# A change to a kernel

A Trainium2 kernel in raw Bass. Each change is traced through the code before it is run; then its result is given, and at the end why.

## The inputs

From the reference program:

~~~python
kernel_name = 'mk_xattn_ffn_d1_seqx_r4_1bff6b'
~~~

The reference program's inputs, by name, type and shape:

~~~text
x: float32 [4, 512, 512]
ctx_2048: float32 [4, 512, 512]
L0_xattn_Wq: float32 [512, 512]
L0_xattn_Wk: float32 [512, 512]
L0_xattn_Wv: float32 [512, 512]
L0_ffn_Wr: float32 [512, 7]
L0_ffn_br: float32 [7]
L0_ffn_gate_bias: float32 [7]
L0_ffn_Wup: float32 [7, 512, 512]
L0_ffn_bup: float32 [7, 512]
L0_ffn_Wgate: float32 [7, 512, 512]
L0_ffn_bgate: float32 [7, 512]
L0_ffn_Wdown: float32 [7, 512, 512]
L0_ffn_bdown: float32 [7, 512]
L0_ffn_Wsu: float32 [512, 512]
L0_ffn_bsu: float32 [512]
L0_ffn_Wsg: float32 [512, 512]
L0_ffn_bsg: float32 [512]
L0_ffn_Wsd: float32 [512, 512]
L0_ffn_bsd: float32 [512]
~~~

## The kernel

This version passes the check below. Parts that the changes do not touch are left out, as marked.

~~~python
from contextlib import ExitStack
import concourse.bass as bass
from concourse import mybir
FP32 = mybir.dt.float32
FP32R = mybir.dt.float32r
ALU = mybir.AluOpType
ACT = mybir.ActivationFunctionType
AX = mybir.AxisListType
P = 128
class Tally:
    def __init__(self, sem):
        self.sem, self.const, self.turns = sem, 0, 0
    def next(self, by=1):
        self.const += by
        return self.now()
    def now(self, less=0):
        return self.turns + (self.const - less)
    def past(self, n):
        return not isinstance(self.turns, int) or self.const > n
def moe_layer(nc, x, ctx_t, wq_t, wkv_t, w_all, b_up_gate, b_down, w_router, b_router, gate_bias, xn_dram, y_dram,
              out):
    TOKENS, D = x.shape
    BATCH = ctx_t.shape[0]
    SEQ = TOKENS // BATCH
    CTX = ctx_t.shape[2]
    DC = D // P
    HD = 16
    TILES = TOKENS // P
    BT = SEQ // P
    MT = CTX // P
    GROUPS = DC
    GH = P // HD
    PAIRS = GH // 2
    ER = w_router.shape[2]
    LN_EPS, RMS_EPS = 1e-5, 1e-6
    with ExitStack() as ctx:
        att = ExitStack()
        def sb(name, shape, dt=FP32):
            return ctx.enter_context(nc.sbuf_tensor(name, shape, dt))
        def ps(name, shape):
            return att.enter_context(nc.psum_tensor(name, shape, FP32))
        def sem(name):
            return ctx.enter_context(nc.semaphore(name))
        x_sb = sb("x_sb", [P, TILES, D])
        ident = sb("ident", [P, P])
        ident_r = sb("ident_r", [P, P], FP32R)
        w_raw = sb("w_raw", [P, 3, DC, D])
        raw_loaded = [sem(f"raw_loaded{m}") for m in range(3)]
        stats = sb("stats", [P, 6])
        power = sb("power", [P, 2 * 8])
        mean_sq = sb("mean_sq", [P, 3, 2 * 8])
        rsqrt = sb("rsqrt", [P, 3, 2 * 8])
        gate = sb("gate", [P, TILES, ER])
        wr = sb("wr", [P, DC, ER])
        brt, gbt = sb("brt", [P, ER]), sb("gbt", [P, ER])
        mv2 = sb("mv2", [P, BT, 2])
        def asb(name, shape, dt=FP32):
            return att.enter_context(nc.sbuf_tensor(name, shape, dt))
        mv = asb("mv", [P, TILES, 2])
        rstd = asb("rstd", [P, TILES])
        wq = asb("wq", [P, DC, D])
        wkv = w_raw[:, 1:].rearrange("p m c n -> p (m c n)").rearrange("p (c g n) -> p c g n", c=DC, n=2 * P)
        wkv_hi, wkv_lo = (asb(n, [P, DC, GROUPS, 2 * P], FP32R) for n in ("wkv_hi", "wkv_lo"))
        ctx_sb = asb("ctx_sb", [P, DC, CTX])
        ctx_hi, ctx_lo = (asb(n, [P, DC, CTX], FP32R) for n in ("ctx_hi", "ctx_lo"))
        xn_t = asb("xn_t", [P, DC, SEQ])
        xn = asb("xn", [P, 2, D])
        raw = asb("raw", [P, 2, 2 * GH, HD])
        sq = asb("sq", [P, 2 * GH, HD])
        qn = asb("qn", [P, 2, 2 * GH, HD])
        split = asb("split", [P, 2, 2, GH, 4, HD])
        q_stack = asb("q_stack", [P, 2, PAIRS, SEQ], FP32R)
        k_stack = asb("k_stack", [P, 2, PAIRS, CTX], FP32R)
        v_sb = asb("v_sb", [P, 2, MT, GH, 2 * HD])
        probs = asb("probs", [P, 2, 4, SEQ])
        o_sb = asb("o_sb", [P, SEQ])
        o_n = asb("o_n", [P, BT, 4, HD])
        rec = asb("rec", [P, BT, 4])
        xt2 = asb("xt2", [P, 2, DC, P])
        zeros = asb("zeros", [P, 1, D])
        scores = ps("scores", [P, 2, 2, SEQ])
        o_ps = ps("o_ps", [P, SEQ])
        pj = ps("pj", [P, 512])
        tr = ps("tr", [P, 2, 512])
        w_first, w_rest = sem("w_first"), sem("w_rest")
        r_loaded = sem("r_loaded")
        n2_ready = sem("n2_ready")
        n2_stored = [sem("n2_stored0"), sem("n2_stored1")]
        x_first = sem("x_first")
        x_rest = sem("x_rest")
        ctx_loaded = sem("ctx_loaded")
        high_done, wkv_split, ctx_split = sem("high_done"), sem("wkv_split"), sem("ctx_split")
        ones_set = sem("ones_set")
        ident_zero = sem("ident_zero")
        zeros_set, y_filled = sem("zeros_set"), sem("y_filled")
        ident_set = sem("ident_set")
        xn_ready = sem("xn_ready")
        tr_ready = sem("tr_ready")
        tr_free = sem("tr_free")
        k_free = sem("k_free")
        pj_ready = sem("pj_ready")
        pj_free = sem("pj_free")
        split_ready = sem("split_ready")
        sc_ready = sem("sc_ready")
        p_ready = sem("p_ready")
        pv_done = sem("pv_done")
        o_ready = sem("o_ready")
        o_evac = sem("o_evac")
        dve_step = sem("dve_step")
        mean_ready = sem("mean_ready")
        power_set = sem("power_set")
        rsqrt_ready = sem("rsqrt_ready")
        passed = sem("passed")
        block = att.enter_context(nc.Block())
        def bcast(v, n):
            return v.rearrange("(a n) -> a n", a=1).to_broadcast([P, n])
        def loop_over_batches(engine, tallies, turn):
            with engine.Fori(1, BATCH) as r:
                before = [t.const for t in tallies]
                per_turn = [TURN[t.sem.name] for t in tallies]
                for t, n in zip(tallies, per_turn):
                    t.turns = (r - 1) * n
                turn(r)
            for t, n, was in zip(tallies, per_turn, before):
                assert t.const - was == n, (t.sem.name, t.const - was)
                t.turns = 0
                t.const += n * (BATCH - 2)
        transposed = BT + 4 * (2 * BT + 2) + 2 * BT
        k_stacks = 4 * BT
        TURN = {"xn_ready": BT, "n2_ready": BT, "tr_ready": transposed, "tr_free": transposed - k_stacks, "k_free": k_stacks,
                "pj_ready": 4 * BT, "pj_free": 4 * BT, "split_ready": 4 * BT, "sc_ready": 4 * 16,
                "p_ready": 4 * 16, "pv_done": 4 * 8, "o_ready": 8, "o_evac": 8,
                "dve_step": 8 * 2 + 16 * 5 + 2 * BT + BT,
                "rsqrt_ready": 4 * BT + 1}
        PROJECTIONS = {0: 0, 1: 1, 2: 2, 3: 3}
        SPLITS = {2: 0, 3: 1, 5: 3}
        LATE_SPLITS = {3: 2}
        STACKS = {3: 0, 4: 1, 5: 2, 6: 3}
        def bank_order(k, s, first=False, last=False, ln2=None):
            new_batch, i = k == GROUPS - 1 and not last, 8 * k + s - ROUTER_STEP
            return (["x", "x"] * (new_batch and s == 0) + ["q", "k"] * (not last and s in STACKS)
                    + ["x"] * (new_batch and s + 2 < BT) + ["out"] * (s == 6 or (s == 2 and not first))
                    + ["x2"] * (ln2 is not None and 0 <= i < BT) + ["gates"] * (ln2 is not None and 0 < i <= BT))
        ROUTER_STEP = 8 + 7
        @block.gpsimd
        def _(pool):
            nc.gpsimd.memset(ident[:], 0.0).then_inc(ident_zero, 1)
            nc.gpsimd.memset(zeros[:], 0.0).then_inc(zeros_set, 1)
            nc.gpsimd.memset(v_sb[:, :, :, :, HD:], 1.0).then_inc(ones_set, 1)
            pool.wait_ge(ident_zero, 1)
            nc.gpsimd.affine_select(out=ident[:], in_=ident[:], compare_op=ALU.not_equal, fill=1.0, base=0,
                                    pattern=[[-1, P]], channel_multiplier=1).then_inc(ident_set, 1)
            pool.wait_ge(ident_set, 1)
            nc.gpsimd.tensor_copy(ident_r[:], ident[:]).then_inc(ident_set, 1)
            nc.gpsimd.memset(power[:], -0.5).then_inc(power_set, 1)
            pool.wait_ge(power_set, 1)
            def root(n, half, width=2 * GH):
                pool.wait_ge(mean_ready, n + 1)
                nc.gpsimd.tensor_tensor(rsqrt[:, half, 0:width], mean_sq[:, half, 0:width], power[:, 0:width],
                                        ALU.pow).then_inc(rsqrt_ready, 1)
            root(0, 0, BT)
            with pool.Fori(0, GROUPS * BT // 2) as i:
                root(i * 2 + 1, 0)
                root(i * 2 + 2, 1)
            root(GROUPS * BT + 1, 0, TILES - BT)
            per_turn = GROUPS * BT + 1
            with pool.Fori(0, BATCH - 1) as r:
                for n in range(per_turn):
                    at = r * per_turn + (GROUPS * BT + 2 + n)
                    if n < 2 * BT:
                        root(at, n % 2)
                    elif n == 2 * BT:
                        root(at, 2, BT)
                    else:
                        root(at, (n - 1) % 2)
        @block.sync
        def _(sp):
            x_v = x.rearrange("(t p) d -> p t d", p=P)
            sp.dma_start(x_sb[:, 0:BT, :], x_v[:, 0:BT, :]).then_inc(x_first, 16)
            wq_v = wq_t.rearrange("(c p) n -> p c n", p=P)
            wkv_v = wkv_t.rearrange("(c p) (g n) -> p c g n", p=P, n=2 * P)
            sp.dma_start(wq[:, :, 0:P], wq_v[:, :, 0:P]).then_inc(w_first, 16)
            sp.dma_start(wkv[:, :, 0], wkv_v[:, :, 0]).then_inc(w_first, 16)
            sp.dma_start(ctx_sb[:], ctx_t[0, :, :].rearrange("(c p) m -> p c m", p=P)).then_inc(ctx_loaded, 16)
            sp.dma_start(wq[:, :, P:], wq_v[:, :, P:]).then_inc(w_rest, 16)
            sp.dma_start(wkv[:, :, 1:], wkv_v[:, :, 1:]).then_inc(w_rest, 16)
            sp.dma_start(wr[:], w_router).then_inc(r_loaded, 16)
            sp.dma_start(brt[:], bcast(b_router, ER)).then_inc(r_loaded, 16)
            sp.dma_start(gbt[:], bcast(gate_bias, ER)).then_inc(r_loaded, 16)
            sp.dma_start(x_sb[:, BT:, :], x_v[:, BT:, :]).then_inc(x_rest, 16)
            sp.dma_start(w_raw[:, 0], w_all[0, :, 0]).then_inc(raw_loaded[0], 16)
            sp.wait_ge(zeros_set, 1)
            fill = y_dram[2 * TOKENS:, :].rearrange("(s p) d -> p s d", p=P)
            sp.dma_start(fill, zeros[:].to_broadcast([P, fill.shape[1], D])).then_inc(y_filled, 16)
            sp.wait_ge(wkv_split, GROUPS)
            for m in range(1, 3):
                sp.dma_start(w_raw[:, m], w_all[0, :, m]).then_inc(raw_loaded[m], 16)
            with sp.Fori(1, BATCH) as b:
                sp.wait_ge(ctx_split, b * BT)
                sp.dma_start(ctx_sb[:], ctx_t[bass.ds(b, 1), :, :].rearrange("a (c p) m -> p (a c) m", p=P))\
                  .then_inc(ctx_loaded, 16)
                for t in range(BT):
                    sp.wait_ge(n2_ready, (b - 1) * BT + (t + 1))
                    sp.dma_start(xn_dram.rearrange("(t p) d -> p t d", p=P)[:, bass.ds((b - 1) * BT + t, 1), :],
                                 xn[:, t % 2:t % 2 + 1, :]).then_inc(n2_stored[t % 2], 16)
            sp.wait_ge(y_filled, 16)
            for par in range(2):
                sp.wait_ge(n2_stored[par], 16 * (TILES - BT) // 2)
        @block.tensor
        def _(pe):
            xn_r, trr, trf, kf = Tally(xn_ready), Tally(tr_ready), Tally(tr_free), Tally(k_free)
            pjr, spl = Tally(pj_ready), Tally(split_ready)
            scr, pvd, orr = Tally(sc_ready), Tally(pv_done), Tally(o_ready)
            n2r = Tally(n2_ready)
            tallies = [xn_r, trr, trf, kf, pjr, spl, scr, pvd, orr, n2r]
            readers = []
            in_xn_t, in_xt2 = {}, {}
            def take_bank(reader):
                if len(readers) >= 2:
                    before = readers[-2]
                    pe.wait_ge(before.sem, before.now(int(readers[-1] is before)))
                readers.append(reader)
                reader.next()
                trr.next()
            def transposes(sources, rounded=False, reader=None):
                take_bank(reader or trf)
                for i, src in enumerate(sources):
                    at = tr[:, trr.const % 2, i * P:(i + 1) * P]
                    if rounded:
                        last = nc.tensor.transpose(at.bitcast(FP32R), src.bitcast(FP32R), ident_r[:])
                    else:
                        last = nc.tensor.transpose(at, src, ident[:])
                last.then_inc(tr_ready, 1)
            def norm_transposes(t):
                pe.wait_ge(xn_ready, xn_r.next())
                transposes([xn[:, t % 2, c * P:(c + 1) * P] for c in range(DC)])
                in_xn_t[t] = trf.now()
            def project(g, t, batch):
                if batch is not None:
                    pe.wait_ge(ctx_split, batch * BT + (t + 1))
                    pe.wait_ge(tr_free, in_xn_t[t])
                pjr.next()
                if pjr.past(1):
                    pe.wait_ge(pj_free, pjr.now(1))
                for c in range(DC):
                    nc.tensor.matmul(pj[:, 0:P], xn_t[:, c, t * P:(t + 1) * P], wq[:, c, g * P:(g + 1) * P],
                                     start=(c == 0), stop=(c == DC - 1))
                for c in range(DC):
                    for rows, w in ((ctx_hi, wkv_hi), (ctx_hi, wkv_lo), (ctx_lo, wkv_hi)):
                        last = nc.tensor.matmul(pj[:, P:3 * P], rows[:, c, t * P:(t + 1) * P], w[:, c, g, :],
                                                start=(c == 0 and rows is ctx_hi and w is wkv_hi),
                                                stop=(c == DC - 1 and rows is ctx_lo))
                last.then_inc(pj_ready, 1)
            def stack_transposes(t):
                pe.wait_ge(split_ready, spl.next())
                for qk in range(2):
                    rows = split[:, t % 2, qk].rearrange("p h s d -> p (h s d)")
                    transposes([rows[:, i * P:(i + 1) * P] for i in range(PAIRS)], rounded=True,
                               reader=kf if qk else trf)
            def score(par, s):
                g4, mt = divmod(s, MT)
                for a in range(2):
                    scr.next()
                    if scr.past(2):
                        pe.wait_ge(p_ready, scr.now(2))
                    hp = g4 * 2 + a
                    for i in range(2):
                        rows = slice(64 * i, 64 * i + 64)
                        last = nc.tensor.matmul(scores[:, a, i, :], k_stack[rows, par, hp, mt * P:(mt + 1) * P],
                                                q_stack[rows, par, hp, :], start=True, stop=True)
                    last.then_inc(sc_ready, 1)
            def weigh(par, s, behind):
                g4, mt = divmod(s, MT)
                pe.wait_ge(p_ready, scr.now(behind))
                if mt == 0:
                    if orr.past(0):
                        pe.wait_ge(o_evac, orr.now())
                for j in range(4):
                    last = nc.tensor.matmul(o_ps[32 * j:32 * j + 32, :], v_sb[:, par, mt, 4 * g4 + j, :],
                                            probs[:, s % 2, j, :], start=(mt == 0), stop=(mt == MT - 1))
                pvd.next()
                last.then_inc(pv_done, 1)
                if mt == MT - 1:
                    orr.next()
            def out_transposes():
                pe.wait_ge(o_evac, orr.now())
                transposes([o_sb[:, t * P:(t + 1) * P] for t in range(BT)])
            def norm2_transposes(i):
                pe.wait_ge(n2_ready, n2r.next())
                transposes([xn[:, i % 2, c * P:(c + 1) * P] for c in range(DC)])
                in_xt2[i] = trf.now()
            def gates(i):
                take_bank(trf)
                pe.wait_ge(tr_free, in_xt2[i])
                for c in range(DC):
                    last = nc.tensor.matmul(tr[:, trr.const % 2, 0:ER], xt2[:, i % 2, c, :], wr[:, c, :],
                                            start=(c == 0), stop=(c == DC - 1))
                last.then_inc(tr_ready, 1)
            def unit(k, batch, first=False, last=False, ln2=None):
                par, nxt = k % 2, (k + 1) % GROUPS
                new_batch = k == GROUPS - 1 and not last
                for s in range(8):
                    if s == 0:
                        pe.wait_ge(tr_free, trf.now())
                        pe.wait_ge(k_free, kf.now())
                    score(par, s)
                    if new_batch and s == 0:
                        norm_transposes(0)
                        norm_transposes(1)
                    if not last and s in STACKS:
                        stack_transposes(STACKS[s])
                    if first and s == 0:
                        pe.wait_ge(wkv_split, 2)
                    if not last and s in PROJECTIONS:
                        project(nxt, PROJECTIONS[s], batch + 1 if new_batch else None)
                    if s:
                        weigh(par, s - 1, 2)
                    elif not first:
                        weigh(1 - par, 7, 2)
                    if new_batch and s + 2 < BT:
                        norm_transposes(s + 2)
                    if s == 6 or (s == 2 and not first):
                        out_transposes()
                    i = 8 * k + s - ROUTER_STEP
                    if ln2 is not None and 0 <= i < BT:
                        norm2_transposes(i)
                    if ln2 is not None and 0 < i <= BT:
                        gates(i - 1)
            pe.wait_ge(ident_set, 2)
            pe.wait_ge(ones_set, 1)
            norm_transposes(0)
            norm_transposes(1)
            pe.wait_ge(w_first, 32)
            pe.wait_ge(wkv_split, 1)
            project(0, 0, 0)
            norm_transposes(2)
            norm_transposes(3)
            project(0, 1, 0)
            project(0, 2, 0)
            stack_transposes(0)
            project(0, 3, 0)
            for t in range(1, BT):
                stack_transposes(t)
            pe.wait_ge(w_rest, 32)
            unit(0, 0, first=True)
            pe.wait_ge(wkv_split, GROUPS)
            unit(1, 0)
            unit(2, 0)
            pe.wait_ge(r_loaded, 48)
            def turn(r):
                unit(3, r - 1)
                for k in range(3):
                    unit(k, r, ln2=r - 1)
            loop_over_batches(pe, tallies, turn)
            unit(3, BATCH - 1, last=True)
            weigh(1, 7, 0)
            out_transposes()
        @block.scalar
        def _(act):
            scr, steps, trr = Tally(sc_ready), Tally(pv_done), Tally(tr_ready)
            def group_out():
                act.wait_ge(pv_done, steps.now())
                nc.scalar.copy(o_sb[:], o_ps[:]).then_inc(o_evac, 1)
            def k_stack_out(par, t):
                act.wait_ge(tr_ready, trr.now())
                src = tr[:, trr.const % 2, :].rearrange("p (a b) -> p a b", b=P)
                nc.scalar.copy(k_stack[:, par, :, t * P:(t + 1) * P], src).then_inc(k_free, 1)
            def unit(k, first=False, last=False, ln2=None):
                for s in range(8):
                    for a in range(2):
                        act.wait_ge(sc_ready, scr.next())
                        if a == 0 and steps.past(1):
                            act.wait_ge(pv_done, steps.now(1))
                        nc.scalar.activation(probs[:, s % 2, 2 * a:2 * a + 2, :], scores[:, a], ACT.Exp,
                                             scale=float(HD) ** 0.5).then_inc(p_ready, 1)
                    for what in bank_order(k, s, first, last, ln2):
                        trr.next()
                        if what == "k":
                            k_stack_out(1 - k % 2, STACKS[s])
                    if s == 4 or (s == 0 and not first):
                        group_out()
                    steps.next()
            act.wait_ge(w_first, 32)
            nc.scalar.copy(wkv_hi[:, :, 0], wkv[:, :, 0]).then_inc(high_done, 1)
            act.wait_ge(ctx_loaded, 16)
            nc.scalar.copy(ctx_hi[:], ctx_sb[:]).then_inc(high_done, 1)
            act.wait_ge(w_rest, 32)
            for g in range(1, GROUPS):
                nc.scalar.copy(wkv_hi[:, :, g], wkv[:, :, g]).then_inc(high_done, 1)
            trr.next(BT)
            for t in range(BT):
                trr.next(2)
                k_stack_out(0, t)
            for k in range(3):
                unit(k, first=(k == 0))
            def turn(r):
                unit(3)
                for k in range(3):
                    unit(k, ln2=r - 1)
            loop_over_batches(act, [scr, steps, trr], turn)
            unit(3, last=True)
            group_out()
        @block.vector
        def _(dve):
            trr, trf, pjr, step = Tally(tr_ready), Tally(tr_free), Tally(pj_ready), Tally(dve_step)
            rsq = Tally(rsqrt_ready)
            tallies = [trr, trf, pjr, step, rsq]
            def done(ins):
                ins.then_inc(dve_step, 1)
                dve.wait_ge(dve_step, step.next())
            def root():
                dve.wait_ge(rsqrt_ready, rsq.next())
            def stat(t):
                done(nc.vector.bn_stats(stats[:], x_sb[:, t, :]))
                done(nc.vector.bn_aggr(mv[:, t, :], stats[:]))
            def wkv_low(g):
                dve.wait_ge(high_done, g + 1 if g == 0 else g + 2)
                nc.vector.tensor_tensor(wkv_lo[:, :, g], wkv[:, :, g], wkv_hi[:, :, g].bitcast(FP32), ALU.subtract)\
                  .then_inc(wkv_split, 1)
            def ctx_low(t):
                cols = slice(t * P, (t + 1) * P)
                nc.vector.tensor_tensor(ctx_lo[:, :, cols], ctx_sb[:, :, cols], ctx_hi[:, :, cols].bitcast(FP32),
                                        ALU.subtract).then_inc(ctx_split, 1)
            def split_context(batch, t):
                dve.wait_ge(ctx_loaded, batch * 16 + 16)
                cols = slice(t * P, (t + 1) * P)
                done(nc.vector.tensor_copy(ctx_hi[:, :, cols], ctx_sb[:, :, cols]))
                ctx_low(t)
            def ask_deviations(tiles):
                n = tiles.stop - tiles.start
                nc.vector.tensor_scalar(mean_sq[:, 0, 0:n], mv[:, tiles, 1], LN_EPS, None, ALU.add)\
                  .then_inc(mean_ready, 1)
            def deviations(tiles):
                root()
                done(nc.vector.tensor_copy(rstd[:, tiles], rsqrt[:, 0, 0:tiles.stop - tiles.start]))
            def norm(batch, t):
                tile = batch * BT + t
                nc.vector.tensor_scalar(xn[:, t % 2, :], x_sb[:, tile, :], mv[:, tile, 0:1], rstd[:, tile:tile + 1]
                                        if isinstance(tile, int) else rstd[:, bass.ds(tile, 1)],
                                        ALU.subtract, ALU.mult).then_inc(xn_ready, 1)
            def evacuate(dst):
                dve.wait_ge(tr_ready, trr.next())
                src = tr[:, trr.const % 2, :].rearrange("p (a b) -> p a b", b=P)
                nc.vector.tensor_copy(dst, src).then_inc(tr_free, 1)
                trf.next()
            def norm_out(t):
                evacuate(xn_t[:, :, t * P:(t + 1) * P])
            def project_out(par, t):
                dve.wait_ge(pj_ready, pjr.next())
                done(nc.vector.tensor_copy(raw[:, t % 2], pj[:, 0:2 * P].rearrange("p (h d) -> p h d", d=HD)))
                done(nc.vector.tensor_tensor(sq[:], raw[:, t % 2], raw[:, t % 2], ALU.mult))
                sums = mean_sq[:, t % 2]
                done(nc.vector.tensor_reduce(sums, sq[:], axis=AX.X, op=ALU.add))
                nc.vector.tensor_scalar(sums, sums, HD * RMS_EPS, None, ALU.add).then_inc(mean_ready, 1)
                nc.vector.tensor_copy(v_sb[:, par, t, :, 0:HD], pj[:, 2 * P:3 * P].rearrange(
                    "p (h d) -> p h d", d=HD)).then_inc(pj_free, 1)
            def split_out(t):
                root()
                done(nc.vector.tensor_tensor(qn[:, t % 2], raw[:, t % 2], rsqrt[:, t % 2].unsqueeze(2)
                                             .to_broadcast([P, 2 * GH, HD]), ALU.mult))
                q, k = split[:, t % 2, 0], split[:, t % 2, 1]
                twice = [P, GH, 2, HD]
                q_in = qn[:, t % 2, 0:GH, :].unsqueeze(2).to_broadcast(twice)
                k_in = qn[:, t % 2, GH:, :].unsqueeze(2).to_broadcast(twice)
                nc.vector.tensor_copy(q[:, :, 0:2, :].bitcast(FP32R), q_in)
                done(nc.vector.tensor_copy(k[:, :, 0:4:2, :].bitcast(FP32R), k_in))
                nc.vector.tensor_tensor(q[:, :, 2:4, :].bitcast(FP32R), q_in, q[:, :, 0:2, :], ALU.subtract)
                nc.vector.tensor_tensor(k[:, :, 1:4:2, :].bitcast(FP32R), k_in, k[:, :, 0:4:2, :], ALU.subtract)\
                  .then_inc(split_ready, 1)
            def stacks_out(par, t):
                evacuate(q_stack[:, par, :, t * P:(t + 1) * P])
                trr.next()
            def finalize(batch, g, g4):
                dve.wait_ge(tr_ready, trr.next())
                o_t = tr[:, trr.const % 2, :].rearrange("p (t h d) -> p t h d", t=BT, d=2 * HD)
                done(nc.vector.reciprocal(rec[:], o_t[:, :, :, HD]))
                nc.vector.tensor_tensor(o_n[:], o_t[:, :, :, 0:HD],
                                        rec[:].unsqueeze(3).to_broadcast([P, BT, 4, HD]), ALU.mult)\
                  .then_inc(tr_free, 1)
                dve.wait_ge(tr_free, trf.next())
                cols = g * P + g4 * 4 * HD
                xs = x_sb[:, bass.ds(batch * BT, BT), cols:cols + 4 * HD]
                done(nc.vector.tensor_tensor(xs, xs, o_n[:].rearrange("p t h d -> p t (h d)"), ALU.add))
            def second_norm(k, s, batch):
                if k == 0 and s == 7:
                    for t in range(BT):
                        done(nc.vector.bn_stats(stats[:], x_sb[:, bass.ds(batch * BT + t, 1), :]
                                                .rearrange("p a d -> p (a d)")))
                        dve.sem_inc(passed)
                        done(nc.vector.bn_aggr(mv2[:, t, :], stats[:]))
                if k == 0 and s == 7:
                    nc.vector.tensor_scalar(mean_sq[:, 2, 0:BT], mv2[:, :, 1], LN_EPS, None, ALU.add)\
                      .then_inc(mean_ready, 1)
                if k == 1 and s == 1:
                    root()
                    for t in range(2):
                        norm2(batch, t)
                t = 8 * k + s - ROUTER_STEP
                if 0 <= t < BT:
                    evacuate(xt2[:, t % 2])
                    if t + 2 < BT:
                        dve.wait_ge(n2_stored[t % 2], batch * (16 * BT // 2) + 16)
                        norm2(batch, t + 2)
                if 0 < t <= BT:
                    gates_out(batch, t - 1)
            def norm2(batch, t):
                nc.vector.tensor_scalar(xn[:, t % 2, :], x_sb[:, bass.ds(batch * BT + t, 1), :]
                                        .rearrange("p a d -> p (a d)"), mv2[:, t, 0:1], rsqrt[:, 2, t:t + 1],
                                        ALU.subtract, ALU.mult).then_inc(n2_ready, 1)
            def gates_out(batch, t):
                dve.wait_ge(tr_ready, trr.next())
                nc.vector.tensor_tensor(gate[:, bass.ds(batch * BT + t, 1), :],
                                        tr[:, trr.const % 2, 0:ER].unsqueeze(1), brt[:].unsqueeze(1), ALU.add)\
                  .then_inc(tr_free, 1)
                trf.next()
            def unit(k, batch, first=False, last=False, between=None, ln2=None):
                par = k % 2
                new_batch = k == GROUPS - 1 and not last
                before = (batch, k - 1) if k else (batch - 1, GROUPS - 1)
                for s in range(8):
                    if new_batch and s == 0:
                        if not isinstance(batch, int):
                            for par2 in range(2):
                                dve.wait_ge(n2_stored[par2], batch * (16 * BT // 2))
                        norm(batch + 1, 0)
                        norm(batch + 1, 1)
                    if new_batch and s == 0:
                        split_context(batch + 1, 0)
                        for t in range(2):
                            norm_out(t)
                            norm(batch + 1, t + 2)
                    if not last and s in STACKS:
                        stacks_out(1 - par, STACKS[s])
                    if not last and s in SPLITS:
                        split_out(SPLITS[s])
                    if new_batch and s + 1 < BT:
                        split_context(batch + 1, s + 1)
                    if not last and s in PROJECTIONS:
                        project_out(1 - par, PROJECTIONS[s])
                    if new_batch and s + 2 < BT:
                        norm_out(s + 2)
                    if s == 2 and not first:
                        finalize(*before, 1)
                    if s == 6:
                        finalize(batch, k, 0)
                    if not last and s in LATE_SPLITS:
                        split_out(LATE_SPLITS[s])
                    if ln2 is not None:
                        second_norm(k, s, ln2)
                    if between:
                        between(s)
            nc.vector.memset(mean_sq[:], 1.0)
            dve.wait_ge(x_first, 16)
            for t in range(BT):
                stat(t)
            ask_deviations(slice(0, BT))
            wkv_low(0)
            deviations(slice(0, BT))
            norm(0, 0)
            norm(0, 1)
            dve.wait_ge(high_done, 2)
            ctx_low(0)
            ctx_low(1)
            for t in range(2):
                norm_out(t)
                norm(0, t + 2)
            project_out(0, 0)
            norm_out(2)
            norm_out(3)
            ctx_low(2)
            ctx_low(3)
            project_out(0, 1)
            split_out(0)
            project_out(0, 2)
            stacks_out(0, 0)
            split_out(1)
            project_out(0, 3)
            stacks_out(0, 1)
            for t in range(2, BT):
                split_out(t)
                stacks_out(0, t)
            wkv_low(1)
            STATS = [{2: 1, 7: 2}, {0: 1, 1: 1, 2: 1, 7: 2}, {0: 1, 1: 1, 2: 2}]
            others, seen = slice(BT, TILES), [BT]
            def behind(k, s):
                if k == 0 and s < 2:
                    wkv_low(2 + s)
                if k == 0 and s == 2:
                    dve.wait_ge(x_rest, 16)
                for _ in range(STATS[k].get(s, 0)):
                    stat(seen[0])
                    seen[0] += 1
                if k == 2 and s == 3:
                    ask_deviations(others)
                if k == 2 and s == 7:
                    deviations(others)
            for k in range(3):
                unit(k, 0, first=(k == 0), between=lambda s: behind(k, s))
            assert seen[0] == TILES
            def turn(r):
                unit(3, r - 1)
                for k in range(3):
                    unit(k, r, ln2=r - 1)
            loop_over_batches(dve, tallies, turn)
            unit(3, BATCH - 1, last=True)
            finalize(BATCH - 1, GROUPS - 1, 1)
        att.close()
        TS = 2 * P
        NS = TOKENS // TS
        NA = 5
        NB = NS - NA
        MOST = 2 * TOKENS // TS + ER
        COLS = 2 * (MOST + NB)
        PART = (2 * TILES + 2 * NB) // 2
        RUNS = [(0, PART), (PART, 2 * TILES), (2 * TILES + 2 * NA, 3 * TILES)]
        FP16, INT32 = mybir.dt.float16, mybir.dt.int32
        w_sb = sb("w_sb", [P, 2, 2, 3, DC, D], FP32R)
        b_ug = sb("b_ug", [P, 2, 2, DC])
        bd = sb("bd", [P, 2, D])
        xg = sb("xg", [P, 2, D])
        x_hi, x_lo = sb("x_hi", [P, DC, TS], FP32R), sb("x_lo", [P, DC, TS], FP32R)
        u_hi, u_lo = sb("u_hi", [P, DC, TS], FP32R), sb("u_lo", [P, DC, TS], FP32R)
        s_sb, g_sb = sb("s_sb", [P, DC, TS]), sb("g_sb", [P, DC, TS])
        g_hi, g_lo = sb("g_hi", [P, DC, TS], FP32R), sb("g_lo", [P, DC, TS], FP32R)
        y_sb = sb("y_sb", [P, 2, D])
        whole = [P, TILES, ER]
        biased, key = sb("biased", whole), sb("key", whole)
        picked = sb("picked", [P, TILES + 1, ER])
        hot = sb("hot", [P, 2, TILES, ER])
        order, top = sb("order", [P, ER]), sb("top", [P, TILES])
        prob = sb("prob", [P, 2, TILES])
        before = sb("before", [P, P])
        ones = sb("ones", [P, P])
        prefix = sb("prefix", [P, TILES + 1, ER])
        tiles_i, tiles_f = sb("tiles_i", [P, ER], INT32), sb("tiles_f", [P, ER])
        start_f, start_i = sb("start_f", [P, ER + 1]), sb("start_i", [P, ER + 1], INT32)
        pos_f, pos_i = sb("pos_f", [P, 3, TILES]), sb("pos_i", [P, 3, TILES], INT32)
        col_i, col_f = sb("col_i", [P, 3, TILES], INT32), sb("col_f", [P, 3, TILES])
        row_f = sb("row_f", [P, 3, TILES])
        iota_f = sb("iota_f", [P, P])
        token = sb("token", [P, 3, TILES])
        hot_row, hot_col = sb("hot_row", [P, 2 * PART, P], FP16), sb("hot_col", [P, PART, COLS], FP16)
        iota_i = hot_row[:, 0:2, :].rearrange("p a n -> p (a n)").bitcast(INT32)
        token_i = hot_row[:, 2, :].bitcast(INT32)[:, 0:3 * TILES].rearrange("p (k t) -> p k t", t=TILES)
        table_f, table = sb("table_f", [P, COLS]), sb("table", [P, COLS], INT32)
        index = sb("index", [P, 2], INT32)
        yg = w_raw[:].rearrange("p m c n -> p (m c) n")
        RING = 3 * DC
        def two_banks(name):
            return ctx.enter_context(nc.psum_tensor(name, [P, 2, 2, TS], FP32))
        xt_ps, u_ps, z_ps, y_ps = two_banks("xt_ps"), two_banks("u_ps"), two_banks("z_ps"), two_banks("y_ps")
# ... lines 652 to 671 left out
        def routed(engine, head, tile, first_tile=None):
            engine.wait_ge(start_ready, 1)
            def start_of(e):
                at = start_i[0:1, e:e + 1] if isinstance(e, int) else start_i[0:1, bass.ds(e, 1)]
                return engine.value_load(at, min_val=0, max_val=MOST)
            def expert(j, par, nth, first, end):
                head(j, par, nth, first + NA)
                if first_tile is not None:
                    first_tile(j, first + NA, par)
                    first = first + 1
                with engine.Fori(first, end) as i:
                    tile(i + NA, par)
            with engine.Fori(0, ER // 2) as pair:
# ... lines 685 to 691 left out
        def _(sp):
            def load_weights(j):
                for m in range(3):
                    sp.dma_start(w_raw[:, m], w_all[bass.ds(j, 1), :, m].rearrange("a p c n -> p (a c) n"))\
                      .then_inc(raw_loaded[m], 16)
            def load_biases(j, par):
                sp.dma_start(b_ug[:, par], b_up_gate[bass.ds(j, 1)].rearrange("a p m c -> p (a m) c"))\
                  .then_inc(b_loaded[par], 16)
                sp.dma_start(bd[:, par, :], b_down[bass.ds(j, 1), :].to_broadcast([P, D])).then_inc(b_loaded[par], 16)
            for h in range(2):
                sp.dma_start(xg[:, h, :], xn_dram.rearrange("(t p) d -> p t d", p=P)[:, h, :]).then_inc(xg_first, 16)
            load_biases(0, 0)
            load_biases(1, 1)
            for t in range(TILES - BT, TILES):
                sp.wait_ge(n2_ready, t + 1)
                sp.dma_start(xn_dram.rearrange("(t p) d -> p t d", p=P)[:, t, :], y_sb[:, t % 2, :])\
                  .then_inc(n2_stored[t % 2], 16)
            sp.wait_ge(lo_done, 3)
            load_weights(1)
            sp.wait_ge(lo_done, 6)
            load_weights(2)
            def head(j, par, nth, first):
                sp.wait_ge(y_done, first * 2)
                load_biases(j + 1, 1 - par)
                if not isinstance(j, int):
                    sp.wait_ge(lo_done, j * 3 + 6)
                    load_weights(j + 2)
            def tile(n, par):
                for h in range(2):
                    sp.wait_ge(y_done, n * 2 + h + 1)
                    sp.dma_start(y_dram.rearrange("(s p) d -> p s d", p=P)[:, bass.ds((n - NA) * 2 + h, 1), :],
                                 y_sb[:, h:h + 1, :]).then_inc(y_stored, 16)
            routed(sp, head, tile)
            for t in range(TILES):
                sp.wait_ge(added, 2 * t + 2 if t < TILES - 2 else 2 * TILES + (t - (TILES - 3)))
                sp.dma_start(out.rearrange("(t p) d -> p t d", p=P)[:, t, :], x_sb[:, t, :]).then_inc(out_stored, 16)
            sp.wait_ge(out_stored, 16 * TILES)
        @block2.gpsimd
        def _(pool):
            def rows(n):
                pool.wait_ge(xt_ready, 2 * n)
                for h in range(2):
                    pool.dma_start(xg[:, h, :], xn_dram.rearrange("(t p) d -> p t d", p=P)[:, 2 * n + h, :])\
                        .then_inc(xg_loaded, 16)
            def gather(n):
                pool.wait_ge(xt_ready, n * 2)
                pool.wait_ge(table_ready, 1)
                nc.gpsimd.tensor_copy(index[:], table[:, bass.ds((n - NA) * 2, 2)]).then_inc(index_ready, 1)
                pool.wait_ge(index_ready, n - NA + 1)
                pool.sem_inc(passed)
                for h in range(2):
                    nc.gpsimd.indirect_dma_start(
                        out=xg[:, h, :], out_offset=None, in_=xn_dram,
                        in_offset=bass.IndirectOffsetOnAxis(ap=index[:, h:h + 1].bitcast(mybir.dt.uint32), axis=0),
                        ).then_inc(xg_loaded, 16)
            pool.wait_ge(var_ready, 1)
            nc.gpsimd.tensor_tensor(rsqrt[:, 0, 0:BT], mean_sq[:, 0, 0:BT], power[:, 0:BT], ALU.pow).then_inc(rstd_ready, 1)
            nc.gpsimd.iota(iota_i, [[1, P]], base=0, channel_multiplier=0).then_inc(iota_set, 1)
            nc.gpsimd.iota(token_i, [[0, 3], [P, TILES]], base=0, channel_multiplier=1).then_inc(iota_set, 1)
            nc.gpsimd.memset(ones[:], 1.0).then_inc(before_set, 1)
            pool.wait_ge(before_set, 1)
            nc.gpsimd.affine_select(out=before[:], in_=ones[:], compare_op=ALU.is_gt, fill=0.0, base=0,
                                    pattern=[[1, P]], channel_multiplier=-1).then_inc(before_set, 1)
            for n in range(1, NA):
                rows(n)
            for par in range(2):
                pool.wait_ge(n2_stored[par], 16 * TILES // 2)
            gather(NA)
            total = routed(pool, lambda j, par, nth, first: None, lambda n, par: gather(n + 1))
            def result(m):
                if m >= RING:
                    pool.wait_ge(added, m - RING + 1)
                nc.gpsimd.indirect_dma_start(
                    out=yg[:, m % RING, :], out_offset=None, in_=y_dram,
                    in_offset=bass.IndirectOffsetOnAxis(
                        ap=pos_i[:, m % 2, m // 2:m // 2 + 1].bitcast(mybir.dt.uint32), axis=0),
                    ).then_inc(yg_loaded[m % RING], 16)
            gather(total + NA + 1)
            pool.wait_ge(y_stored, total * 32)
            pool.sem_inc(passed)
            pool.wait_ge(lo_done, 3 * (ER + 2))
            for m in range(10):
                result(m)
            gather(total + NA + 2)
            for m in range(10, 2 * TILES):
                result(m)
        @block2.tensor
        def _(pe):
            def norm_transposes(t):
                pe.wait_ge(n2_ready, TILES - BT + t + 1)
                if t >= 2:
                    pe.wait_ge(t2_done, t - 1)
                else:
                    pe.wait_ge(xl_done, t + 1)
                bank = xt_ps[:, t % 2].rearrange("p a n -> p (a n)")
                for c in range(DC):
                    last = nc.tensor.transpose(bank[:, c * P:(c + 1) * P], y_sb[:, t % 2, c * P:(c + 1) * P], ident[:])
                last.then_inc(t2_ready, 1)
            def gates(t):
                pe.wait_ge(t2_done, t + 1)
                place = (s_sb, g_sb)[t % 2]
                at = z_ps[:, 0].rearrange("p a n -> p (a n)")[:, t * ER:(t + 1) * ER]
                for c in range(DC):
                    last = nc.tensor.matmul(at, place[:, c, 0:P], wr[:, c, :], start=(c == 0), stop=(c == DC - 1))
                last.then_inc(gate_part, 1)
            def three(out_ps, stat, mov, first, last):
                for a, b in ((0, 0), (0, 1), (1, 0)):
                    ins = nc.tensor.matmul(out_ps, stat[a], mov[b], start=(first and a + b == 0),
                                           stop=(last and a == 1), skip_group_check=True)
                return ins
# ... lines 802 to 834 left out
            def tile(n, par, ahead=None, behind_up=None, late_x=False, more=True):
# ... lines 836 to 840 left out
                for b in range(2):
                    if not known or n:
                        pe.wait_ge(g_done, n * 4 + (2 * b - 2))
                    if known and n == 0 and b == 0:
# ... lines 845 to 857 left out
                for b in range(2):
                    if not known or n:
                        pe.wait_ge(s_done, n * 4 + (2 * b - 2))
                    else:
# ... lines 862 to 870 left out
                if late_x:
                    pe.wait_ge(window_read, 3)
                    x_transposes(n + 1)
                if not known or n:
                    pe.wait_ge(y_done, n * 2)
                else:
# ... lines 877 to 885 left out
            def last_gates():
                for t in range(BT):
                    norm_transposes(t)
                    if t:
                        gates(t - 1)
                gates(BT - 1)
# ... lines 892 to 896 left out
            tile(4, 0, ahead=lambda: table_part(1), late_x=True)
            def head(j, par, nth, first):
                pe.wait_ge(lo_done, j * 3 + 3)
                pe.sem_inc(passed)
# ... lines 901 to 905 left out
        def _(act):
            def split(j, par, m):
                act.wait_ge(raw_loaded[m], j * 16 + 16)
                nc.scalar.activation(w_sb[:, par, 0, m], w_raw[:, m], ACT.Copy).then_inc(hi_done, 1)
            def x_high(n):
                for b in range(2):
                    act.wait_ge(xt_ready, n * 2 + (b + 1))
                    nc.scalar.activation(x_hi[:, 2 * b:2 * b + 2, :], xt_ps[:, b], ACT.Copy).then_inc(xh_done, 1)
            def tile(n, par, more=True, during_z=None, during_y=None, late_x=False):
                for b in range(2):
                    act.wait_ge(u_ready, n * 2 + (b + 1))
                    for a in range(2):
                        c = 2 * b + a
                        last = nc.scalar.activation(u_hi[:, c, :], u_ps[:, b, a, :], ACT.Identity,
                                                    bias=b_ug[:, par, 0, c:c + 1])
                    last.then_inc(uh_done, 1)
                if more and not late_x:
                    x_high(n + 1)
                if during_z:
                    during_z()
                for b in range(2):
                    act.wait_ge(z_ready, n * 2 + (b + 1))
                    if not isinstance(n, int) or n:
                        act.wait_ge(g_done, n * 4)
                    for a in range(2):
                        c = 2 * b + a
                        nc.scalar.activation(s_sb[:, c, :], z_ps[:, b, a, :], ACT.Silu,
                                             bias=b_ug[:, par, 1, c:c + 1]).then_inc(s_done, 1)
                if late_x:
                    x_high(n + 1)
                if during_y:
                    during_y()
            def splits(j, par, ms):
                return lambda: [split(j, par, m) for m in ms]
            def choice_exp():
                act.wait_ge(sel_ready, 1)
                nc.scalar.activation(prob[:], prob[:], ACT.Exp).then_inc(exp_ready, 1)
            split(0, 0, 0)
            x_high(0)
            split(0, 0, 1)
            split(0, 0, 2)
            act.wait_ge(b_loaded[0], 32)
            tile(0, 0)
            tile(1, 0, during_z=choice_exp, during_y=splits(1, 1, [0]))
            tile(2, 0, during_y=splits(1, 1, [1, 2]))
            tile(3, 0)
            tile(4, 0, late_x=True)
            def head(j, par, nth, first):
                act.wait_ge(b_loaded[par], nth * 32 + 32)
            def first_tile(j, n, par):
                def one():
                    act.wait_ge(y_ready, n * 2)
                    split(j + 1, 1 - par, 0)
                tile(n, par, during_z=one, during_y=splits(j + 1, 1 - par, [1, 2]))
            total = routed(act, head, tile, first_tile)
            act.wait_ge(b_loaded[0], 32 * (ER // 2 + 2))
            for jj in range(NB):
                tile(total + (NA + jj), 0, more=jj < NB - 1)
        @block2.vector
        def _(dve):
            steps = [0]
            def done(ins):
                steps[0] += 1
                ins.then_inc(dve2, 1)
                dve.wait_ge(dve2, steps[0])
            def split(j, par, m):
                dve.wait_ge(hi_done, j * 3 + (m + 1))
                nc.vector.tensor_tensor(w_sb[:, par, 1, m], w_raw[:, m], w_sb[:, par, 0, m].bitcast(FP32),
                                        ALU.subtract).then_inc(lo_done, 1)
            def splits(j, par, ms):
                return lambda: [split(j, par, m) for m in ms]
            def x_low(n):
                for b in range(2):
                    dve.wait_ge(xh_done, n * 2 + (b + 1))
                    two = slice(2 * b, 2 * b + 2)
                    nc.vector.tensor_tensor(x_lo[:, two, :], xt_ps[:, b], x_hi[:, two, :].bitcast(FP32), ALU.subtract)\
                      .then_inc(xl_done, 1)
# ... lines 983 to 990 left out
            def norm(t):
                nc.vector.tensor_scalar(y_sb[:, t % 2, :], x_sb[:, last_batch + t, :], mv2[:, t, 0:1],
                                        rsqrt[:, 0, t:t + 1], ALU.subtract, ALU.mult).then_inc(n2_ready, 1)
# ... lines 994 to 1031 left out
            def chosen():
                nc.vector.tensor_tensor(picked[:, 0:TILES, :], hot[:, 0], hot[:, 1], ALU.add).then_inc(picked_ready, 1)
                done(nc.vector.tensor_tensor(top[:], prob[:, 0, :], prob[:, 1, :], ALU.max))
                nc.vector.tensor_tensor(prob[:], prob[:], top[:].unsqueeze(1).to_broadcast(both), ALU.subtract)\
                  .then_inc(sel_ready, 1)
            def probabilities():
                dve.wait_ge(exp_ready, 1)
                done(nc.vector.tensor_tensor(top[:], prob[:, 0, :], prob[:, 1, :], ALU.add))
                done(nc.vector.reciprocal(top[:], top[:]))
                done(nc.vector.tensor_tensor(prob[:], prob[:], top[:].unsqueeze(1).to_broadcast(both), ALU.mult))
            def prefixes_out():
                dve.wait_ge(window_ready, 1)
                nc.vector.tensor_copy(prefix[:], xt_ps[:, 0].rearrange("p a n -> p (a n)")[:, 0:(TILES + 1) * ER]
                                      .rearrange("p (t e) -> p t e", e=ER)).then_inc(window_read, 1)
# ... lines 1046 to 1068 left out
            def run_of(i):
                begin, end = RUNS[i]
                at = begin if i < 2 else 2 * TILES
                return slice(begin, end), slice(at, at + end - begin), end - begin
            def hot_rows(i):
                pairs, at, n = run_of(i)
                place = row_f[:].rearrange("p k t -> p (k t)")[:, pairs]
                nc.vector.tensor_tensor(hot_row[:, at, :], iota_f[:].unsqueeze(1).to_broadcast([P, n, P]),
                                        place.unsqueeze(2).to_broadcast([P, n, P]), ALU.is_equal)
# ... lines 1078 to 1140 left out
            def steps_of(*parts):
                return lambda: [part() for part in parts]
            dve.wait_ge(b_loaded[0], 32)
            def stored():
                for par in range(2):
                    dve.wait_ge(n2_stored[par], 16 * TILES // 2)
# ... lines 1147 to 1154 left out
            tile(4, 0, x_tile=8, during_z=splits(1, 1, [1]), during_y=splits(1, 1, [2]), late_x=True)
            def head(j, par, nth, first):
                dve.wait_ge(b_loaded[par], nth * 32 + 32)
                dve.sem_inc(passed)
            def first_tile(j, n, par):
                tile(n, par, during_y=splits(j + 1, 1 - par, range(3)))
# ... lines 1161 to 1163 left out
            def add(t):
                for k in range(2):
                    m = 2 * t + k
                    dve.wait_ge(yg_loaded[m % RING], 16 * (m // RING + 1))
                    if k:
                        dve.wait_ge(added, m)
                    nc.vector.scalar_tensor_tensor(x_sb[:, t, :], yg[:, m % RING, :], prob[:, k, t:t + 1], x_sb[:, t, :],
                                                   ALU.mult, ALU.add).then_inc(added, 1)
            def adds(*tiles):
                return lambda: [add(t) for t in tiles]
# ... lines 1174 to 1177 left out
def kernel(**inputs):
# ... lines 1179 to 1206 left out
    args = [nc.dram_tensor(k, v.shape, mybir.dt.from_np(v.dtype), kind="ExternalInput").ap()
            for k, v in arrays.items()]
    n = arrays["x"].shape[0]
    args.append(nc.dram_tensor("xn_dram", (n, d), FP32, kind="Internal").ap())
    args.append(nc.dram_tensor("y_dram", (2 * n + 2 * P * f["Wr"].shape[1], d), FP32, kind="Internal").ap())
    out = nc.dram_tensor("out", arrays["x"].shape, FP32, kind="ExternalOutput").ap()
# ... lines 1213 to 1216 left out
~~~

## The check

Each version is built for the chip and then run in the instruction-level simulator with its race detector on. The run must end, and the outputs must be finite and agree with the reference within bounds. A version can fail by a data race, a semaphore race, a deadlock, NaN or inf, wrong values, a read of memory that it has not written, or a refusal by the build. The simulator fills memory that was never written with NaN and refuses most reads of bytes that still belong to an earlier tile.

## Change 1, to the kernel above

~~~diff
--- before.py
+++ after.py
@@ -133,8 +133,8 @@
                 "dve_step": 8 * 2 + 16 * 5 + 2 * BT + BT,
                 "rsqrt_ready": 4 * BT + 1}
         PROJECTIONS = {0: 0, 1: 1, 2: 2, 3: 3}
-        SPLITS = {2: 0, 3: 1, 5: 3}
-        LATE_SPLITS = {3: 2}
+        SPLITS = {2: 0, 3: 1}
+        LATE_SPLITS = {3: 2, 4: 3}
         STACKS = {3: 0, 4: 1, 5: 2, 6: 3}
         def bank_order(k, s, first=False, last=False, ln2=None):
             new_batch, i = k == GROUPS - 1 and not last, 8 * k + s - ROUTER_STEP
~~~

### Trace

1. The diff has one hunk.
 - `SPLITS` loses `5: 3`, so `split_out(3)` leaves the early slot of s=5, after `stacks_out(.., 2)`.
 - `LATE_SPLITS` gains `4: 3`, so `split_out(3)` runs at the end of s=4, after `stacks_out(.., 1)`.
 - Touched: `qn[:, 1]`, `split[:, 1]` (q and k halves), reads of `raw[:, 1]` and `rsqrt[:, 1]`, semaphores `rsqrt_ready`, `dve_step`, `split_ready`. Shapes and PE, ACT and Pool code stay.

2. Counts. Each unit still runs splits 0, 1, 2, 3 in that order: s=2 early, s=3 early, s=3 late, s=4 late. Each makes one `rsq.next()`, two `done` steps and one `split_ready` increment. The per-turn totals `"split_ready": 4 * BT`, `"rsqrt_ready": 4 * BT + 1` and the `dve_step` entry therefore hold, and the assert in `loop_over_batches` is met. The extra root in `second_norm` sits at k=1, s=1, before any split of that unit, so Pool's order matches.

3. Does the earlier `root()` block for ever? The increment it needs follows `project_out(.., 3)` at s=3, whose `.then_inc(mean_ready, 1)` is already issued by Vector. Pool's `root` waits only for `mean_ready`. PE at s=4 needs `split_ready` for t=1, issued at s=3 early. No cycle forms.

4. Are the sources of split 3 complete? `raw[:, 1]` is written by `project_out(.., 3)` under `done`, and `rsqrt[:, 1]` is covered by `root()`. The next write to `raw[:, 1]` is projection 1 of the next unit. `qn[:, 1]` of split 1 has only Vector readers, and those precede several waited Vector steps. These accesses close.

5. Who still reads `split[:, 1]`? With t=1, t % 2 = 1. PE at s=4 runs `stack_transposes(1)`: the `for qk in range(2)` loop first issues the q transposes from `split[:, 1, 0]` and increments `tr_ready`, then calls `take_bank(kf)` and issues the k transposes from `split[:, 1, 1]`, with a second `tr_ready` increment. Split 3 rewrites both halves.

6. Which of these has Vector waited for at s=4? `stacks_out` does `evacuate(q_stack...)`, whose `dve.wait_ge(tr_ready, trr.next())` covers only the q increment. The following bare `trr.next()` counts the k increment without waiting. Number the unit's increments from the one for q1 as T+1, so k1 is T+2; Vector waits for T+1. Writing the q half is therefore ordered. Writing `split[:, 1, 1]` through `done(nc.vector.tensor_copy(k[:, :, 0:4:2, :].bitcast(FP32R), k_in))` needs T+2, which has not been waited for.

7. Could another line at s=4 supply that order? `PROJECTIONS` ends at s=3, so no `pj_ready` wait occurs. `finalize` runs only at s=2 and s=6. `split_context` and `norm_out` need s < 3 and s < 2. The `second_norm` branches for k=0, s=4 and k=1, s=4 do nothing, and k=2, s=4 gives t = 5, past BT = 4. `root()` reaches back only to Vector's own `mean_ready`, and the `done` waits are Vector's own. Nothing reaches PE's k1.

8. Could k1 be ordered by PE's own bank wait? For k1, `readers[-1]` is `trf` (q1) and `readers[-2]` is `kf` (k0), so PE waits for Scalar's `k_free`. Scalar may be late, being busy with the exponentials, while Vector goes on after q1. That widens the window instead of closing it. Even without it, the Trainium skill's architecture page says engines run in parallel and synchronize only through semaphores.

9. How did the other placements hold? At the old slot, `stacks_out(.., 2)` waited for q2's `tr_ready`, which PE issues after k1; the TensorE page states that matmuls complete in program order, so k1 was finished. For `LATE_SPLITS` entry 3: 2, `project_out(.., 3)` at s=3 waits for a `pj_ready` from a projection that PE issues after k0. The prologue's `split_out(3)` follows `stacks_out(0, 2)`. Only the new slot lacks such a later PE increment.

10. First trip: unit(0), s=4, batch 0, par 0. The write of the k half and the final `k[:, :, 1:4:2, :]` subtract both race with the k1 transposes' reads. Every unit except the last repeats it. If a write lands early, k rows of tile 3 enter tile 1's `k_stack`, which would also spoil values.

11. Weighing: counts, liveness and sources close. The missing order between PE's k1 reads and Vector's split 3 writes exists on every schedule, and wrong values would need unlucky timing. The forecast is a data race on `split[:, 1, 1]`, reported in the first unit.

Verdict before the run: it fails with a data race (chance of passing: 4 in 100).

### Result

The version failed with a data race.

~~~text
RaceCondition: Single-core race (core 0)
WRITE(split) without proper synchronization with prior op READ(split) which is PE instruction #221, but this WRITE is only synchronized with PE instructions through #220.
Prior Instruction I-513 :  PE Matmult wait:S[k_free]>=5 out=[dt.float32r@tr_set:[[1024, 128], [1, 128]]] in=[dt.float32r@ident_r_set:[[128, 128], [1, 128]], dt.float32r@split_set+1536:[[2048, 128], [1, 128]]] start_tensor_calc=True stop_tensor_calc=True is_transpose=True tile_size=(128, 128) tile_position=(0, 0) 
Current Instruction I-3233 : DVE TensorCopy out=[dt.float32r@split_set+1536:[[2048, 128], [32, 16], [1, 16]]] in=[dt.float32@qn_set+384:[[512, 128], [16, 8], [0, 2], [1, 16]]]  update:S[dve_step]++1
~~~

## Trying a fix

Steps 5 and 6 found this fault: PE #221, the first k1 transpose, waits for `k_free` >= 5 and reads `split` at +1536, while DVE I-3233 writes there knowing PE only through #220. The repair must supply Vector's wait for k1's `tr_ready`, already counted by `stacks_out`.

~~~diff
--- before.py
+++ after.py
@@ -545,4 +545,5 @@
                         finalize(batch, k, 0)
                     if not last and s in LATE_SPLITS:
+                        dve.wait_ge(tr_ready, trr.now())
                         split_out(LATE_SPLITS[s])
                     if ln2 is not None:
~~~

At s=4 `trr.now()` includes k1, whose increment sits on its last transpose, so both k-half writes follow all its reads. No tally moves. The new risk is a deadlock, but k1 needs only k0's `k_free`, which Scalar gives at s=3 without any later Vector step. At s=3 the wait names k0, already covered by projection 3. Later increments come from PE in order, so no semaphore race is expected. Chance of passing: 94 in 100.

The patched version passed the check.

The run confirms the cure; the patched version was not run on a chip. All of split 3, its q half too, now waits for k1, an overlap given up; the s=3 wait adds no order. The forecast's "k1 needs only k0's `k_free`" is false at k=2 with `ln2`: `gates(3)` sits between, so k1 waits for its `tr_free`. Vector gives it in `gates_out` at s=3, so no deadlock follows.

## Why change 1 failed

A wait on a semaphore orders only what precedes the counted increment. The code's wait counts decide the case, with the Trainium skill's TensorE page, where matmuls complete in program order. Before the change, the wait for q2 in `stacks_out(.., 2)` protected the k half.

A chip could be harmed (not run): engines synchronize only through semaphores, and k1 may still be waiting for its bank while Vector writes.

The trace in hindsight. The forecast was right. Steps 5 and 6 decided it and hold. Step 8's wait of k1 for Scalar's `k_free` is confirmed for the first unit, and step 10's first trip by the same count. Step 8 is too wide for k=2 with `ln2`: there i = 4 at s=3, so `gates(3)` takes a bank between k0 and q1, and k1 waits for `tr_free` instead; that wait does not order Vector's write either. The failing run settles that no other line at s=4 of the first unit orders the write. The patched version passes with split 3 still at s=4, so step 3's finding that the earlier slot does not block holds, now with the added wait. The possible value damage in step 10 was not shown by a run. No step leaned on a left-out line.

To carry over. When a write into a two-slot buffer is moved earlier, find the wait that covers the last read of that slot; a counter advanced without a wait (`trr.next()` for a stack another engine evacuates) orders nothing.
